# A change to a kernel

A Trainium2 kernel in Tile for eight cores. Each change is traced through the code before it is run; then its result is given, and at the end why.

## The inputs

From the reference program:

~~~python
kernel_name = 'mk_seq_preln_d2_jaxref_r8_d79041'
~~~

The reference program's inputs, by name, type and shape, before any split over the cores:

~~~text
L0_attn_x: bfloat16 [1, 2048, 128]
L0_attn_Wq: bfloat16 [128, 128]
L0_attn_Wk: bfloat16 [128, 128]
L0_attn_Wv: bfloat16 [128, 128]
L0_attn_Wo: bfloat16 [128, 128]
L0_ffn_router_w: bfloat16 [8, 128]
L0_ffn_gate_w: bfloat16 [8, 352, 128]
L0_ffn_up_w: bfloat16 [8, 352, 128]
L0_ffn_down_w: bfloat16 [8, 128, 352]
L1_attn_w_qkv: bfloat16 [128, 3072]
L1_attn_w_conv: bfloat16 [16, 1, 13, 1]
L1_attn_w_fc: bfloat16 [1024, 128]
L1_attn_b_fc: bfloat16 [128]
L1_ffn_gate_w: bfloat16 [8, 128]
L1_ffn_wg: bfloat16 [8, 64, 128]
L1_ffn_wu: bfloat16 [8, 64, 128]
L1_ffn_wd: bfloat16 [8, 128, 64]
L1_ffn_sg: bfloat16 [64, 128]
L1_ffn_su: bfloat16 [64, 128]
L1_ffn_sd: bfloat16 [128, 64]
~~~

## The kernel

This version passes the check below. Parts that the changes do not touch are left out, as marked.

~~~python
import numpy as np
import ml_dtypes
import concourse.bass as bass
from concourse import mybir
BF = mybir.dt.bfloat16
FH = mybir.dt.float16
F32 = mybir.dt.float32
ACT = mybir.ActivationFunctionType
ALU = mybir.AluOpType
AX = mybir.AxisListType
LNEXP = "natural_log_exp_and_others"
GROUPS = [list(range(8))]
# ... lines 13 to 26 left out
def _tables():
    b = ml_dtypes.bfloat16
    sl = _slopes()
# ... lines 30 to 34 left out
    hi = al.astype(b).astype(np.float32)
    mid = (al - hi).astype(b).astype(np.float32)
    lo = (al - hi - mid).astype(b).astype(np.float32)
# ... lines 38 to 65 left out
def kernel(tc, ins, outs):
    nc = tc.nc
    out = outs[0]
    V, S, G, T = nc.vector, nc.scalar, nc.gpsimd, nc.tensor
# ... lines 70 to 78 left out
    ):
        def ps(shape, dt=F32, tag="ps", bufs=6, name="pst"):
            return pp.tile(shape, dt, tag=tag, bufs=bufs, name=name)
        def acc(shape, dt=F32, name="acc"):
            return pp.tile(shape, dt, tag="acc", bufs=2, name=name)
        def st(shape, dt, name):
            return sb.tile(shape, dt, name=name)
        def rt(shape, dt, tag, bufs):
            return sb.tile(shape, dt, name=tag, tag=tag, bufs=bufs)
        def mm(o, l, r, start=True, stop=True):
            T.matmul(o, lhsT=l, rhs=r, start=start, stop=stop, skip_group_check=True)
# ... lines 90 to 92 left out
        wl0 = st([128, 4, 128], BF, "wl0")
        for i, n in enumerate(("Wq", "Wk", "Wv")):
            S.dma_start(out=wl0[:, i, :], in_=ins["L0_attn_" + n][:, :])
        cb = st([128, 704], BF, "cb")
        S.dma_start(out=cb[:], in_=cb_d[:, :])
# ... lines 98 to 104 left out
        gown = st([88, 4, 128], BF, "gown")
        uown = st([88, 4, 128], BF, "uown")
        for t, n in ((gown, "gate"), (uown, "up")):
# ... lines 108 to 110 left out
        chh = st([128, 288], FH, "chh")
# ... lines 112 to 116 left out
        nc.sync.dma_start(out=wl0[:, 3, :], in_=ins["L0_attn_Wo"][:, :])
# ... lines 118 to 136 left out
        rselh = st([16, 256], FH, "rselh")
# ... lines 138 to 141 left out
        identf = st([128, 128], F32, "identf")
        G.memset(identf[:], 1.0)
# ... lines 144 to 156 stand in the diff
        qp = qk[:, :, 0:16, :]
        kp = qk[:, :, 16:32, :]
        V.memset(qk[:, 0:2, 0:16, 24:32], 0.0)
        V.memset(qk[:, 0:2, 0:16, 25:29], 1.0)
        vaug = st([128, 3, 16, 17], FH, "vaug")
# ... lines 162 to 164 left out
        i13 = st([64, 64], F32, "i13")
        V.tensor_scalar(i13[:], identf[0:64, 0:64], 3.25, None, op0=ALU.mult)
        blk4 = st([128, 4], F32, "blk4")
        for hh in range(4):
            G.memset(blk4[32 * hh : 32 * hh + 32, :], 0.0)
            G.memset(blk4[32 * hh : 32 * hh + 32, hh : hh + 1], 1.0)
        abd = st([64, 64], F32, "abd")
        V.memset(abd[:], 0.0)
        xna = st([128, 2, 132], FH, "xna")
        V.memset(xna[:, :, 128:132], 1.0)
        vz = st([1, 128], FH, "vz")
        V.memset(vz[:], 0.0)
        vph = st([16, 148], FH, "vph")
        V.memset(vph[:], 0.0)
        wa_own = st([128, 1088], BF, "wa_own")
        V.memset(wa_own[96:128, 960:1088], 0.0)
        G.tensor_copy(qk[:, :, 16:32, 24:32], kconst)
        for t in range(13):
            if t == 6:
                G.tensor_scalar(vph[:, t : t + 1], wcv[:, 12 - t : 13 - t], 1.0, None, op0=ALU.add)
            else:
                G.tensor_copy(vph[:, t : t + 1], wcv[:, 12 - t : 13 - t])
        nc.sync.dma_start(out=vpad[0:127].unsqueeze(0), in_=vz[0:1, 0:127])
        nc.sync.dma_start(out=vpad[127:2367].rearrange("(h n) -> h n", h=16), in_=vph[:, 0:140])
        band = st([128, 16, 140], FH, "band")
        vsrc = bass.AP(tensor=vpad[:].tensor, offset=0, ap=[[1, 128], [1, 2240]])
        nc.sync.dma_start(out=band[:].rearrange("p h n -> p (h n)"), in_=vsrc)
        jrev = st([128, 128], FH, "jrev")
# ... lines 193 to 198 stand in the diff
        wb_own = st([128, 512], FH, "wb_own")
        wb = st([128, 8, 512], FH, "wb")
        wc_own = st([128, 256], BF, "wc_own")
        wc = st([128, 8, 256], BF, "wc")
        xe_own = st([128, 16], FH, "xe_own")
        xT = st([128, 8, 16], FH, "xT")
        a2a_own = st([64, 8, 130], F32, "a2a_own")
        a2a = st([64, 8, 130], F32, "a2a")
        g_own = st([128, 128], FH, "g_own")
        gall = st([128, 8, 128], FH, "gall")
# ... lines 209 to 214 left out
        ) as cc:
# ... lines 216 to 221 left out
            def warm(n, cols=512):
                w_ = ps([128, 512], name="warm")
                for _ in range(n):
                    mm(w_[:, 0:cols], ident[:], zer[:, 0:cols])
            qkvT = st([128, 3, 128], BF, "qkvT")
            fown = st([128, 2, 128], FH, "fown")
            shT = st([128, 2, 128], BF, "shT")
# ... lines 229 to 248 stand in the diff
            def b_qkvT():
                tp = ps([128, 4, 128], BF, name="tp")
                for i in range(3):
                    T.transpose(tp[:, i, :], qkvw[:, i, :], ident[:])
                T.transpose(tp[:, 3, :], wl0[:, 3, :], ident[:])
                S.copy(qkvT[:], tp[:, 0:3, :])
                S.copy(woT[:], tp[:, 3, :])
            def b_m():
                for hp in range(2):
                    m_ps = ps([128, 256], name="m_ps")
                    r = slice(64 * hp, 64 * hp + 64)
                    mm(m_ps[:, 0:128], qkvT[r, 0, :], qkvT[r, 1, :], start=True)
                    mm(m_ps[:, 128:256], qkvT[r, 1, :], qkvT[r, 0, :], start=False)
                    S.activation(wb_own[:, 256 * hp : 256 * hp + 256], m_ps[:], ACT.Copy, scale=0.125)
                allgather(1, wb, wb_own)
            def b_f():
                for hp in range(2):
                    f_ps = ps([128, 128], name="f_ps")
                    r = slice(64 * hp, 64 * hp + 64)
                    mm(f_ps[:], qkvT[r, 2, :], wfc[r, :])
                    S.copy(fown[:, hp, :], f_ps[:])
            def b_wc():
                tp = ps([128, 4, 128], BF, name="tp")
                T.transpose(tp[:, 0, :], f1w[:], ident[:])
                T.transpose(tp[:, 1, :], shw[:], ident[:])
                T.transpose(tp[0:64, 2, :], wds[:, 0, :], ident[:])
                T.transpose(tp[64:128, 2, :], wds[:, 0, :], ident[:])
                T.transpose(tp[0:64, 3, :], wds[:, 1, :], ident[:])
                f1T = st([128, 256], BF, "f1T")
# ... lines 278 to 283 stand in the diff
                S.copy(shT[:, 0, :], c_ps[:, 128:256])
                allgather(2, wc, wc_own)
            def b_rw():
# ... lines 287 to 293 stand in the diff
                o_ps = ps([128, 8], name="wr_ps")
                mm(o_ps[:], wof[:], rwT[:, 0:8])
                S.copy(wr0[:], o_ps[:])
                S.copy(xTf[:], xTb[:, 0:2, :].rearrange("p a b -> p (a b)"))
            def b_th():
                th_ps = ps([128, 16, 12], name="th_ps")
                mm(th_ps[:, :, 0:6], rselh[:, 0:128], band[0:16, :, 128:134])
                mm(th_ps[:, :, 6:12], rselh[:, 128:256], band[0:16, :, 122:128])
                S.copy(th[:], th_ps[:])
            def ln_stats(a, name):
# ... lines 304 to 308 left out
                S.activation(lnv[:], mv[:, 1:2], ACT.Ln, bias=epsc[:])
                rstd = st([128, 1], F32, name + "_rstd")
# ... lines 311 to 316 stand in the diff
            wT = st([128, 384], BF, "wT")
            V.tensor_copy(wT[:], w_ps[:])
# ... lines 319 to 321 left out
            S.copy(wch[:], wc_ps[:])
            x_ps = ps([128, 3, 128], BF, name="x_ps")
            for c in range(3):
                T.transpose(x_ps[:, c, :], x3[:, c, :], ident[:])
# ... lines 326 to 335 left out
            V.tensor_scalar(thr[:], mv0[:, :, 1], 1e-5, 1e-12, op0=ALU.add, op1=ALU.mult)
            V.tensor_scalar(qk[:, 2, 16:32, 28], qk[:, 2, 16:32, 24], vt[:, 1:2], None, op0=ALU.mult)
            r_pss = []
            for c in range(3):
                r_ps = ps([128, 48, 8], name="r_ps")
                r_pss.append(r_ps)
# ... lines 342 to 346 left out
            qT2 = st([128, 2, 4, 128], BF, "qT2")
            sq, ss, sc, qh = [st([128, 3, 32, 8], F32, "sq"), st([128, 3, 32], F32, "ss"), st([128, 3, 32], F32, "sc"), st([128, 3, 32, 8], F32, "qh")]
            def tr4(src, dst, eng):
                tp = ps([128, 4, 128], BF, name="tp")
# ... lines 351 to 358 stand in the diff
                S.activation(sc[:, c], ss[:, c], ACT.Ln)
                S.activation(sc[:, c], sc[:, c], ACT.Exp, scale=-0.5)
                V.tensor_tensor(qh[:, c], r_pss[c][:, 0:32, :], sc[:, c].unsqueeze(2).broadcast_to((128, 32, 8)), op=ALU.mult)
            ln0 = st([128, 3], F32, "ln0")
            rstd0 = st([128, 3], F32, "rstd0")
            for c in range(3):
                S.copy(qk[:, c, :, 0:8], qh[:, c])
                G.tensor_copy(kp[:, c, :, 8:16], qk[:, c, 16:32, 0:8])
                if c < 2:
                    G.tensor_copy(qp[:, c, :, 16:24], qk[:, c, 0:16, 0:8])
                V.tensor_tensor(kp[:, c, :, 16:24], qh[:, c, 16:32, :], kp[:, c, :, 0:8], op=ALU.subtract)
                if c < 2:
# ... lines 371 to 387 stand in the diff
                    mm(edge, ident[:], msk64.unsqueeze(1).broadcast_to((128, 2, 2, 32)), stop=False)
                    tiles.append((hh, s_ps))
                for gi in range(2):
                    g = 2 * g2 + gi
                    for I in range(4):
                        for hh, s_ps in tiles:
                            r = slice(32 * hh, 32 * hh + 32)
                            keys = kT[r, g, c : c + 2, :].rearrange("p a b -> p (a b)")
                            T.matmul(
# ... lines 397 to 409 stand in the diff
                tiles = []
                late = g2 == 1 or hp == 1
                for hh in (2 * hp, 2 * hp + 1):
                    s_ps = ps([128, 2, 2, 128], name="st_ps")
                    if not late:
                        mm(s_ps[:], ident[:], tri.unsqueeze(1).broadcast_to((128, 2, 2, 128)), stop=False)
                    tiles.append((hh, s_ps))
                for gi in range(2):
                    g = 2 * g2 + gi
                    for seg in range(2):
                        for hh, s_ps in tiles:
                            r = slice(32 * hh, 32 * hh + 32)
                            mm(s_ps[:, gi, seg, :], kT[r, g, c + seg, :], qT2[r, c, g, :], start=(late and gi == 0 and seg == 0), stop=(gi == 1))
                for k, (hh, s_ps) in enumerate(tiles):
                    pT = rt([128, 2, 2, 128], FH, "pT", 6)
                    if late:
                        pe = rt([128, 2, 2, 128], FH, "pe", 3) if g2 == 1 else rt([128, 2, 2, 128], F32, "pe32", 3)
                        S.activation(pe[:], s_ps[:], ACT.Exp)
                    else:
                        S.activation(pT[:], s_ps[:], ACT.Exp)
                    eng = (engs or (G, V))[k] if g2 == 1 else G
                    if not late:
                        pass
                    elif eng is G:
                        G.affine_select(out=pT[:, :, 0, :], in_=pe[:, :, 0, :], pattern=[[0, 2], [-1, 128]], compare_op=ALU.is_ge, fill=0.0, base=0, channel_multiplier=1)
                        G.affine_select(out=pT[:, :, 1, :], in_=pe[:, :, 1, :], pattern=[[0, 2], [1, 128]], compare_op=ALU.is_ge, fill=0.0, base=-1, channel_multiplier=-1)
                    else:
                        V.tensor_tensor(pT[:], pe[:], win.unsqueeze(1).broadcast_to((128, 2, 2, 128)), op=ALU.min)
                    pend.append((c, g2, hh, pT))
            seen = set()
            def pv(n):
                for _ in range(n):
                    c, g2, hh, pT = pend.pop(0)
                    for gi in range(2):
                        h = 4 * (2 * g2 + gi) + hh
# ... lines 445 to 478 stand in the diff
            msk = st([128, 2, 8], BF, "msk")
            mT = st([8, 256], BF, "mT")
            def post(c):
# ... lines 482 to 486 left out
                S.copy(oh[:], o_ps[:, :, 0:8])
                of = st([128, 16, 8], F32, f"of{c}")
                V.tensor_tensor(of[:], oh[:], o_ps[:, :, 8:16], op=ALU.add)
                V.tensor_tensor(of[:], of[:], rden[:].unsqueeze(2).broadcast_to((128, 16, 8)), op=ALU.mult)
                yield
                oT_ps = ps([128, 128], name="oT_ps")
                T.transpose(oT_ps[:], of[:].rearrange("p a b -> p (a b)"), identf[:])
                oT = st([128, 128], F32, f"oT{c}")
                V.tensor_copy(oT[:], oT_ps[:])
                yield
# ... lines 497 to 501 left out
                V.tensor_tensor(x1[:, c, :], a_ps[:], x3[:, c, :], op=ALU.add)
# ... lines 503 to 506 left out
                yield
                mT_ps = ps([8, 128], BF, name="mT_ps")
                T.transpose(mT_ps[:], msk[:, c, :], ident[:])
                V.tensor_copy(mT[:, cs], mT_ps[:])
                V.tensor_scalar(xn2[:, c, :], x1[:, c, :], mv[:, 0:1], rstd[:], op0=ALU.subtract, op1=ALU.mult)
                yield
                t_ps = ps([128, 128], BF, name="t_ps")
# ... lines 514 to 530 stand in the diff
            pv(2)
            xm = st([128, 2, 8, 128], BF, "xm")
            xmm = st([128, 2, 8, 128], BF, "xmm")
            y_pss = []
            quads = []
            for e4 in range(2):
                quads.append(([(e, j) for e in (4 * e4, 4 * e4 + 1) for j in range(2)], 128))
                quads.append(([(e, j) for e in (4 * e4 + 2, 4 * e4 + 3) for j in range(2)], 128))
                quads.append(([(e, 2) for e in range(4 * e4, 4 * e4 + 4)], 96))
            work = [(c, u, m) for c in range(2) for u, m in quads]
            gs, hbs = {}, {}
            def gmm(i):
                c, units, m = work[i]
                g_ps = ps([128, 4, 128], name="g_ps")
                for k, (e, j) in enumerate(units):
# ... lines 546 to 549 left out
            def umm(i):
                c, units, m = work[i]
                u_ps = ps([128, 4, 128], name="u_ps")
                for k, (e, j) in enumerate(units):
                    mm(u_ps[0:m, k, :], wa[:, e, 352 + 128 * j : 352 + 128 * j + m], xm[:, c, e, :], start=(k == 0))
                hb = rt([128, 4, 128], BF, "hb", 5)
                V.tensor_tensor(hb[0:m], u_ps[0:m], gs[i][0:m], op=ALU.mult)
                hbs[i] = hb
            def down(i):
                c, units, m = work[i]
                if i % 6 == 0:
                    y_pss.append(acc([128, 128], name="y_ps"))
                for k, (e, j) in enumerate(units):
# ... lines 563 to 565 left out
                    )
            def xmask(c, e4):
# ... lines 568 to 596 stand in the diff
                down(i - 3)
            S.preload_act_table_set(LNEXP)
# ... lines 599 to 604 left out
            xnT = st([128, 256], FH, "xnT")
            xrT = st([128, 2, 128], FH, "xrT")
            sts = []
            for c in range(2):
                V.tensor_tensor(x2[:, c, :], y_pss[c][:], x1[:, c, :], op=ALU.add)
            for c in range(2):
                sts.append(ln_stats(x2[:, c, :], f"l1{c}"))
            for c in range(2):
                V.tensor_scalar(xna[:, c, 0:128], x2[:, c, :], sts[c][0][:, 0:1], sts[c][1][:], op0=ALU.subtract, op1=ALU.mult)
            e_ps = ps([128, 16], name="e_ps")
            for c in range(2):
                mm(e_ps[:], xna[:, c, 0:128], selm[:, 16 * c : 16 * c + 16], start=(c == 0), stop=(c == 1))
            V.tensor_copy(xe_own[:], e_ps[:])
            allgather(3, xT, xe_own)
            G.tensor_tensor(x2b[:], x2[:], bfc[:].unsqueeze(1).broadcast_to((128, 2, 128)), op=ALU.add)
            xt_ps = ps([128, 2, 128], FH, name="xt_ps")
            xr_ps = ps([128, 2, 128], name="xr_ps")
            for c in range(2):
                T.transpose(xt_ps[:, c, :], xna[:, c, 0:128], identh[:])
                mm(xr_ps[:, c, :], xna[:, c, 0:128], jrev[:])
            S.copy(xnT[:], xt_ps[:].rearrange("p a b -> p (a b)"))
            S.copy(xrT[:], xr_ps[:])
            xl = xT[:, :, 12:16]
            ko_ps = ps([128, 2, 32], name="ko_ps")
            for hp in range(2):
                mm(ko_ps[:, hp, :], wb_own[:, 256 * hp + 128 : 256 * hp + 256], xl)
            xlc = st([128, 32], FH, "xlc")
            V.tensor_copy(xlc[:].rearrange("p (a b) -> p a b", a=8), xl)
            ko = st([128, 2, 32], FH, "ko")
            S.copy(ko[:], ko_ps[:])
            k_ps = ps([128, 16, 32], name="k_ps")
            q_ps = ps([128, 16, 32], name="q_ps")
# ... lines 637 to 639 left out
            KT = st([128, 16, 32], FH, "KT")
# ... lines 641 to 643 left out
            for hp in range(2):
                mm(s2o[32 * hp : 32 * hp + 32, :], xlc[:], ko[:, hp, :])
            s2 = ps([128, 4, 32], name="s2")
            for hh in range(4):
                mm(s2[32 * hh : 32 * hh + 32, :, :], xlc[:], KT[:].rearrange("p (g a) k -> p g a k", a=4)[:, :, hh, :])
            for h in range(16):
# ... lines 650 to 656 stand in the diff
            s3s = []
            def s3_mm():
                for g2 in range(2):
                    s3 = ps([128, 2, 256], name="s3")
                    for k in range(2):
                        g = 2 * g2 + k
                        mm(s3[:, k, :], QT[:, 128 * g : 128 * g + 128], xnT[:])
                    s3s.append(s3)
            def s3_max(g2):
                V.tensor_reduce(nm3[:, 2 * g2 : 2 * g2 + 2], s3s[g2][:], axis=AX.X, op=ALU.max, negate=True)
# ... lines 667 to 693 stand in the diff
            V.tensor_tensor(e2t[:], s2[:], m2[:].unsqueeze(2).broadcast_to((128, 4, 32)), op=ALU.subtract)
            S.activation(e2t[:], e2t[:], ACT.Exp)
            nmo = st([64, 1], F32, "nmo")
            V.tensor_reduce(nmo[:], s2o[:], axis=AX.X, op=ALU.max, negate=True)
# ... lines 698 to 711 stand in the diff
                r = slice(32 * hp, 32 * hp + 32)
                V.tensor_scalar(abd[r, r], eo[r, :], ro[r, 0:1], None, op0=ALU.mult)
            at_ps = ps([64, 64], name="at_ps")
            T.transpose(at_ps[:], abd[:], identf[0:64, 0:64])
            cm = st([128, 1], F32, "cm")
            V.tensor_reduce(cm[:], cs_ps[:], axis=AX.X, op=ALU.max)
            dg = st([128, 128], F32, "dg")
# ... lines 719 to 724 stand in the diff
            mm(y0_ps[:], atb[:], atb[:])
            cmax = st([64, 1], F32, "cmax")
            V.tensor_reduce(cmax[:], cb_ps[:], axis=AX.X, op=ALU.max)
            cinv = st([64, 1], F32, "cinv")
            V.reciprocal(cinv[:], cmax[:])
            fin = {}
# ... lines 731 to 783 stand in the diff
            s1s, t1s, d1s = {}, {}, {}
            def s1_mm(c):
# ... lines 786 to 789 left out
            def s1_max(c):
                m1 = st([128, 16], F32, f"m1_{c}")
                V.tensor_reduce(m1[:], s1s[c][:], axis=AX.X, op=ALU.max)
                d1s[c] = m1
            def s1_exp(c):
# ... lines 795 to 798 left out
            def s1_sum(c):
                d1_ = st([128, 16], F32, f"d1c_{c}")
# ... lines 801 to 820 stand in the diff
            def comb_w():
                mx = st([64, 1], F32, "mx")
                V.tensor_reduce(mx[:], a2a[:, :, 129], axis=AX.X, op=ALU.min)
                S.activation(wr[:], a2a[:, :, 129], ACT.Exp, bias=mx[:], scale=-1.0)
            def comb(r_):
                if r_ == 0:
                    V.tensor_scalar(uc[:], a2a[:, 0, 0:129], wr[:, 0:1], None, op0=ALU.mult)
                else:
                    V.scalar_tensor_tensor(uc[:], in0=a2a[:, r_, 0:129], scalar=wr[:, r_ : r_ + 1], in1=uc[:], op0=ALU.mult, op1=ALU.add)
            def comb_n():
                rl = st([64, 1], F32, "rl")
                V.reciprocal(rl[:], uc[:, 128:129])
# ... lines 833 to 850 stand in the diff
                    run(bg[k_])
            Zt = fin["Zt"]
            zu_ps = ps([128, 64], name="zu_ps")
            mm(zu_ps[:], un[:], Zt[:])
            zu = st([128, 64], FH, "zu")
            V.tensor_copy(zu[:], zu_ps[:])
            g_ps = ps([128, 128], name="g_ps2")
            for k in range(4):
                hp = k % 2
# ... lines 860 to 870 stand in the diff
            xx3 = st([128, 2, 128], F32, "xx3")
            xf3 = st([128, 2, 128], F32, "xf3")
            xb3 = st([128, 2, 128], BF, "xb3")
            xxT = acc([128, 256], name="xxT")
            for c in range(2):
                mm(xxT[:, 128 * c : 128 * c + 128], x2b[:, c, :], identf[:], start=(c == 0), stop=False)
            sts = []
            yas = []
            for c in range(2):
                ya_ps = ps([128, 128], name="ya_ps")
                for r_ in range(8):
                    mm(ya_ps[:], acT[:, r_ // 2, 128 * c : 128 * c + 128], gall[:, r_, :], start=(r_ == 0), stop=(r_ == 7))
                yas.append(ya_ps)
            for r_ in range(8):
                mm(xxT[:], gall[:, r_, :], acT[:, r_ // 2, :], start=False, stop=(r_ == 7))
            for c in range(2):
# ... lines 887 to 893 stand in the diff
                mm(l3_ps[:, c, :], xf3[:, c, :], rwT[:, 8:16])
            gps, ups, shp = [], [], []
            sh_ps = ps([128, 2, 128], name="sh_ps")
            for c in range(2):
                g_ = ps([128, 8, 64], name="g_")
                mm(g_[:], xb3[:, c, :], wc[:, :, 0:64])
                gps.append(g_)
            for c in range(2):
                u_ = ps([128, 8, 64], name="u_")
                mm(u_[:], xb3[:, c, :], wc[:, :, 64:128])
                ups.append(u_)
                mm(sh_ps[:, c, :], xb3[:, c, :], shT[:, 0, :], start=(c == 0))
# ... lines 906 to 912 left out
            for c in range(2):
                V.tensor_scalar(hr[:, c : c + 1], sts[c][1][:], 0.5, None, op0=ALU.mult)
            for c in range(2):
                S.activation(th3[:, c, :], dl[:, c, :], ACT.Tanh, scale=hr[:, c : c + 1])
                V.max(top[:, c, :], dl[:, c, :])
            sg = st([128, 2, 9, 64], BF, "sg1")
            for c in range(2):
                S.activation(sg[:, c, 0:8, :], gps[c][:], ACT.Silu, scale=sts[c][1][:])
                S.activation(sg[:, c, 8, :], sh_ps[:, c, 0:64], ACT.Silu, scale=sts[c][1][:])
            den = st([128, 2, 8], F32, "den")
            V.tensor_scalar(den[:], th3[:], -1.0, 1.0, op0=ALU.mult, op1=ALU.add)
            V.reciprocal(den[:], den[:])
            e3 = st([128, 2, 8], F32, "e3")
            V.scalar_tensor_tensor(e3[:], in0=th3[:], scalar=1.0, in1=den[:], op0=ALU.add, op1=ALU.mult)
            es = st([128, 2], F32, "es")
            V.tensor_reduce(es[:], e3[:], axis=AX.X, op=ALU.add)
# ... lines 929 to 932 left out
            for c in range(2):
                V.tensor_tensor(es[:, c : c + 1], es[:, c : c + 1], sts[c][1][:], op=ALU.mult)
                V.scalar_tensor_tensor(cw[:, c, :], in0=dl[:, c, :], scalar=top[:, c, 1:2], in1=e3[:, c, :], op0=ALU.is_ge, op1=ALU.mult)
                V.tensor_scalar(cw[:, c, :], cw[:, c, :], es[:, c : c + 1], None, op0=ALU.mult)
            hTs = []
            for c in range(2):
                V.tensor_tensor(uw[:, c, 0:8, :], ups[c][:], cw[:, c, :].unsqueeze(2).broadcast_to((128, 8, 64)), op=ALU.mult)
                V.tensor_scalar(uw[:, c, 8, :], sh_ps[:, c, 64:128], sts[c][1][:], None, op0=ALU.mult)
                V.tensor_tensor(h1[:, c], uw[:, c], sg[:, c], op=ALU.mult)
                h_ps = ps([128, 5, 128], BF, name="h_ps")
                hf = h1[:, c].rearrange("p a b -> p (a b)")
                for j in range(5):
# ... lines 945 to 953 stand in the diff
                hT = hTs[c]
                mm(f_ps[:], hT[0:64, 4, :], shT[0:64, 1, :], start=True, stop=False)
                for j in range(4):
                    mm(f_ps[:], hT[:, j, :], wdm[:, j, :], start=False, stop=(j == 3))
                V.tensor_tensor(y_own[c][:], f_ps[:], xx3[:, c, :], op=ALU.add)
                allgather(6 + c, yall[c], y_own[c])
                nc.sync.dma_start(out=out[0].rearrange("(r c p) d -> c p r d", r=8, c=2)[c], in_=yall[c][:])
~~~

## The check

Each version is built for the chip and then run in the instruction-level simulator with its race detector on. The run must end, and the outputs must be finite and agree with the reference within bounds. A version can fail by a data race, a semaphore race, a deadlock, NaN or inf, wrong values, a read of memory that it has not written, or a refusal by the build. The simulator fills memory that was never written with NaN and refuses most reads of bytes that still belong to an earlier tile. Tile gives a tile its slot at its first write; tiles of one tag take their slots in the order in which the code first writes them, while other ready work may be reordered; a deadlock over slots is found when the kernel is built.

## Change 1, to the kernel above

~~~diff
--- before.py
+++ after.py
@@ -144,13 +144,13 @@
         G.affine_select(out=identf[:], in_=identf[:], pattern=[[1, 128]], compare_op=ALU.is_equal, fill=0.0, base=0, channel_multiplier=-1)
         ident = st([128, 128], BF, "ident")
         V.tensor_copy(ident[:], identf[:])
+        zer = st([128, 512], BF, "zer")
+        V.memset(zer[:], 0.0)
         cen_t = st([128, 128], BF, "cen")
         V.tensor_scalar(cen_t[:], identf[:], -1.0 / 128, None, op0=ALU.add)
         cen = cen_t[:]
         identh = st([128, 128], FH, "identh")
         V.tensor_copy(identh[:], identf[:])
-        zer = st([128, 512], BF, "zer")
-        V.memset(zer[:], 0.0)
         epsc = st([128, 1], F32, "epsc")
         V.memset(epsc[:], 1e-5)
         qk = st([128, 3, 32, 32], BF, "qk")
@@ -193,6 +193,7 @@
         G.memset(jrev[:], 1.0)
         G.affine_select(out=jrev[:], in_=jrev[:], pattern=[[1, 128]], compare_op=ALU.is_equal, fill=0.0, base=-127, channel_multiplier=1)
         sel0 = st([8, 8, 128], BF, "sel0")
+        wof = st([128, 128], F32, "wof")
         G.memset(sel0[:], 1.0)
         G.affine_select(out=sel0[:], in_=sel0[:], pattern=[[1, 8], [0, 128]], compare_op=ALU.is_equal, fill=0.0, base=0, channel_multiplier=-1)
         wa = st([128, 8, 1088], BF, "wa")
@@ -229,20 +230,25 @@
             rwT = st([128, 16], F32, "rwT")
             rwb = st([128, 16], BF, "rwb")
             wr0 = st([128, 8], F32, "wr0")
-            wof = st([128, 128], F32, "wof")
             xTf = st([128, 256], F32, "xTf")
             woT = st([128, 128], F32, "woT")
             th = st([128, 16, 12], FH, "th")
-            def b_gu(t, o):
+            bt = {}
+            def b_gu_t(t, n):
                 tp = ps([128, 352], BF, name="tp")
                 for j in range(4):
                     T.transpose(tp[:, 88 * j : 88 * j + 88], t[:, j, :], ident[0:88, 0:88])
-                S.copy(wa_own[:, o : o + 352], tp[:])
-            def b_down():
+                bt[n] = tp
+            def b_gu_c(n, o):
+                S.copy(wa_own[:, o : o + 352], bt[n][:])
+            def b_down_t():
                 tp = ps([128, 3, 128], BF, name="tp")
                 for j in range(3):
                     m = 96 if j == 2 else 128
                     T.transpose(tp[0:m, j, :], down_own[:, 128 * j : 128 * j + m], ident[:])
+                bt["d"] = tp
+            def b_down_c():
+                tp = bt["d"]
                 S.copy(wa_own[:, 704:960], tp[:, 0:2, :].rearrange("p a b -> p (a b)"))
                 S.copy(wa_own[0:96, 960:1088], tp[0:96, 2, :])
                 allgather(0, wa, wa_own)
@@ -278,6 +284,9 @@
                 S.copy(f1T[:], tp[:, 0:2, :].rearrange("p a b -> p (a b)"))
                 S.copy(wc_own[:, 128:256], tp[:, 2, :])
                 S.copy(shT[0:64, 1, :], tp[0:64, 3, :])
+                bt["f1T"] = f1T
+            def b_wc2():
+                f1T = bt["f1T"]
                 c_ps = ps([128, 256], name="cen_ps")
                 mm(c_ps[:], cen, f1T[:])
                 S.copy(wc_own[:, 0:128], c_ps[:, 0:128])
@@ -287,7 +296,7 @@
                 tp = ps([128, 16], BF, name="tp")
                 T.transpose(tp[:], rw[:], ident[0:16, 0:16])
                 S.copy(rwb[:], tp[:])
-                G.tensor_copy(wof[:], wl0[:, 3, :])
+            def b_rw2():
                 c_ps = ps([128, 16], name="rw_ps")
                 mm(c_ps[:], cen, rwb[:])
                 S.copy(rwT[:], c_ps[:])
@@ -311,6 +320,7 @@
                 S.activation(rstd[:], lnv[:], ACT.Exp, scale=-0.5)
                 return mv, rstd
             warm(6)
+            G.tensor_copy(wof[:], wl0[:, 3, :])
             w_ps = ps([128, 384], BF, name="w_ps")
             for i in range(3):
                 T.transpose(w_ps[:, 128 * i : 128 * i + 128], wl0[:, i, :], ident[:])
@@ -351,8 +361,17 @@
                 for g in range(4):
                     T.transpose(tp[:, g, :], src[:, 4 * g : 4 * g + 4, :], ident[:])
                 (S.copy if eng is S else V.tensor_copy)(dst, tp[:])
+            warm(4)
+            b_gu_t(gown, "g")
+            b_gu_t(uown, "u")
+            warm(3)
             for c in range(3):
                 S.activation(sq[:, c], r_pss[c][:, 0:32, :], ACT.Square)
+            b_gu_c("g", 0)
+            b_gu_c("u", 352)
+            b_down_t()
+            warm(4)
+            for c in range(3):
                 V.tensor_reduce(ss[:, c], sq[:, c], axis=AX.X, op=ALU.add)
                 V.tensor_scalar(ss[:, c], ss[:, c], thr[:, c : c + 1], None, op0=ALU.max)
             for c in range(3):
@@ -371,17 +390,16 @@
                     V.tensor_tensor(qp[:, c, :, 8:16], qh[:, c, 0:16, :], qp[:, c, :, 0:8], op=ALU.subtract)
             S.activation(ln0[:], mv0[:, :, 1], ACT.Ln, bias=epsc[:])
             S.activation(rstd0[:], ln0[:], ACT.Exp, scale=-0.5)
-            warm(5)
+            b_down_c()
             tr4(kp[:, 0], kT[:, :, 0, :], S)
             tr4(qp[:, 0], qT1[:, 0], V)
             tr4(kp[:, 1], kT[:, :, 1, :], V)
             for c in range(3):
                 S.activation(vaug[:, c, :, 0:8], r_pss[c][:, 32:48, :], ACT.Copy, scale=rstd0[:, c : c + 1])
-            b_gu(gown, 0)
-            b_gu(uown, 352)
             nm = st([128, 2, 16], F32, "nm")
-            def max_pair(c, g2, hp):
-                tiles = []
+            mts = {}
+            def max_mm(c, g2, hp):
+                tiles = mts[c, g2, hp] = []
                 for hh in (2 * hp, 2 * hp + 1):
                     s_ps = ps([128, 2, 160], name="s_ps")
                     edge = bass.AP(tensor=s_ps[:].tensor, offset=s_ps[:].offset, ap=[s_ps[:].ap[0], [160, 2], [128, 2], [1, 32]])
@@ -397,13 +415,13 @@
                                 s_ps[32 * I : 32 * I + 32, gi, :], lhsT=qT1[r, c, g, 32 * I : 32 * I + 32], rhs=keys[:, 32 * I : 32 * I + 160],
                                 start=False, stop=(gi == 1), skip_group_check=True, tile_position=(32 * hh, 32 * I),
                             )
-                for hh, s_ps in tiles:
+            def max_red(c, g2, hp):
+                for hh, s_ps in mts[c, g2, hp]:
                     h0 = 8 * g2 + hh
                     V.tensor_reduce(nm[:, c, h0 : h0 + 5 : 4], s_ps[:], axis=AX.X, op=ALU.max, negate=True)
             def max_fin(c):
                 V.tensor_copy(qp[:, c, :, 24], nm[:, c, :])
                 V.tensor_tensor(qp[:, c, :, 29], nm[:, c, :], qp[:, c, :, 24], op=ALU.subtract)
-                tr4(qp[:, c], qT2[:, c], V)
             o_pss = [acc([128, 16, 17], name=f"o_ps{c}") for c in range(2)]
             pend = []
             def st_pair(c, g2, hp, engs=None):
@@ -445,34 +463,47 @@
                         for seg in range(2):
                             mm(o_pss[c][:, h, :], pT[:, gi, seg, :], vaug[:, c + seg, h, :], start=c not in seen, stop=True)
                             seen.add(c)
-            max_pair(0, 0, 0)
+            max_mm(0, 0, 0)
+            max_mm(0, 0, 1)
+            max_red(0, 0, 0)
             for c in range(3):
                 V.scalar_tensor_tensor(vaug[:, c, :, 8:16], in0=r_pss[c][:, 32:48, :], scalar=rstd0[:, c : c + 1], in1=vaug[:, c, :, 0:8], op0=ALU.mult, op1=ALU.subtract)
-            max_pair(0, 0, 1)
+            max_mm(0, 1, 0)
+            max_red(0, 0, 1)
+            max_mm(0, 1, 1)
+            max_red(0, 1, 0)
             tr4(kp[:, 2], kT[:, :, 2, :], S)
-            b_down()
-            max_pair(0, 1, 0)
             tr4(qp[:, 1], qT1[:, 1], S)
+            max_red(0, 1, 1)
+            max_fin(0)
             b_qkvT()
-            max_pair(0, 1, 1)
-            max_fin(0)
+            max_mm(1, 0, 0)
+            max_red(1, 0, 0)
+            tr4(qp[:, 0], qT2[:, 0], V)
             b_m()
-            max_pair(1, 0, 0)
+            max_mm(1, 0, 1)
+            max_red(1, 0, 1)
             st_pair(0, 0, 0)
-            b_f()
-            max_pair(1, 0, 1)
+            b_wc()
+            max_mm(1, 1, 0)
+            max_red(1, 1, 0)
             st_pair(0, 0, 1)
             b_rw()
-            pv(1)
-            max_pair(1, 1, 0)
+            max_mm(1, 1, 1)
+            max_red(1, 1, 1)
+            max_fin(1)
             st_pair(0, 1, 0)
+            b_wc2()
             pv(2)
-            max_pair(1, 1, 1)
+            tr4(qp[:, 1], qT2[:, 1], V)
             st_pair(0, 1, 1)
+            b_rw2()
             pv(2)
-            max_fin(1)
-            pv(1)
-            b_wc()
+            st_pair(1, 0, 0)
+            pv(2)
+            b_f()
+            st_pair(1, 0, 1)
+            pv(2)
             x1 = st([128, 2, 128], F32, "x1")
             xn2 = st([128, 2, 128], BF, "xn2")
             xb = st([128, 2, 128], BF, "xb")
@@ -514,17 +545,14 @@
                 T.transpose(t_ps[:], xn2[:, c, :], ident[:])
                 V.tensor_copy(xb[:, c, :], t_ps[:])
                 yield
-            st_pair(1, 0, 0)
-            pv(2)
             p0 = post(0)
             next(p0)
-            st_pair(1, 0, 1)
-            next(p0)
-            pv(2)
             st_pair(1, 1, 0)
             next(p0)
             pv(2)
+            next(p0)
             st_pair(1, 1, 1, (V, V))
+            pv(2)
             next(p0)
             pv(2)
             next(p0)
@@ -568,29 +596,34 @@
                 b_ps = ps([128, 4, 128], name="b_ps")
                 for k in range(4):
                     mm(b_ps[:, k, :], sel0[:, 4 * e4 + k, :], mT[:, 128 * c : 128 * c + 128], start=(k == 0))
+                S.copy(xmm[:, c, 4 * e4 : 4 * e4 + 4, :], b_ps[:])
+            def xmul(c, e4):
                 v_ = slice(4 * e4, 4 * e4 + 4)
-                S.copy(xmm[:, c, v_, :], b_ps[:])
                 V.tensor_tensor(xm[:, c, v_, :], xmm[:, c, v_, :], xb[:, c, :].unsqueeze(1).broadcast_to((128, 4, 128)), op=ALU.mult)
             p1 = post(1)
             next(p1)
             xmask(0, 0)
+            xmask(0, 1)
             next(p1)
+            xmul(0, 0)
             next(p1)
-            b_th()
-            xmask(0, 1)
+            xmul(0, 1)
             S.preload_act_table(ACT.Silu)
             gmm(0)
+            next(p1)
             gmm(1)
-            next(p1)
             umm(0)
             next(p1)
+            xmask(1, 0)
             gmm(2)
             umm(1)
-            xmask(1, 0)
+            xmask(1, 1)
             gmm(3)
+            xmul(1, 0)
             umm(2)
             down(0)
-            xmask(1, 1)
+            xmul(1, 1)
+            b_th()
             for i in range(4, 12):
                 gmm(i)
                 umm(i - 1)
@@ -650,7 +683,6 @@
                 b = 256 * (h % 2)
                 mm(q_ps[:, h, :], wb[:, h // 2, b : b + 128], xl)
             QT = st([128, 512], FH, "QT")
-            S.copy(QT[:], q_ps[:].rearrange("p a b -> p (a b)"))
             nm3 = st([128, 4], F32, "nm3")
             p3 = st([128, 4, 256], FH, "p3")
             p3T = st([128, 2, 512], FH, "p3T")
@@ -667,27 +699,24 @@
                 for k in range(2):
                     g = 2 * g2 + k
                     S.activation(p3[:, g, :], s3s[g2][:, k, :], ACT.Exp, bias=nm3[:, g : g + 1])
-            def s3_tr():
-                for c in range(2):
-                    tp = ps([128, 4, 128], FH, name="tp")
-                    for g in range(4):
-                        T.transpose(tp[:, g, :], p3[:, g, 128 * c : 128 * c + 128], identh[:])
-                    (V.tensor_copy if c else S.copy)(p3T[:, c, :], tp[:].rearrange("p a b -> p (a b)"))
+            def s3_tr(c):
+                tp = ps([128, 4, 128], FH, name="tp")
+                for g in range(4):
+                    T.transpose(tp[:, g, :], p3[:, g, 128 * c : 128 * c + 128], identh[:])
+                S.copy(p3T[:, c, :], tp[:].rearrange("p a b -> p (a b)"))
+            def s3_u(lo, hi):
+                u3 = ps([64, 3, 130], name="u3")
+                for s_ in range(lo, hi):
+                    for c in range(2):
+                        mm(u3[:, s_ - lo, 0:129], p3T[:, c, 64 * s_ : 64 * s_ + 64], xna[:, c, 0:129], start=(c == 0), stop=(c == 1))
+                S.copy(a2a_own[:, lo:hi, 0:129], u3[:, 0 : hi - lo, 0:129])
             def s3_send():
                 mm_ps = ps([64, 4, 2], name="mm_ps")
                 mm(mm_ps[:, :, 0], identf[:, 0:64], nm3[:])
                 mm(mm_ps[:, :, 1], identf[:, 64:128], nm3[:])
-                for i, sl in enumerate(((0, 3), (3, 6), (6, 8))):
-                    u3 = ps([64, 3, 130], name="u3")
-                    for s_ in range(*sl):
-                        for c in range(2):
-                            mm(u3[:, s_ - sl[0], :], p3T[:, c, 64 * s_ : 64 * s_ + 64], xna[:, c, 0:130], start=(c == 0), stop=(c == 1))
-                    n = sl[1] - sl[0]
-                    S.copy(a2a_own[:, sl[0] : sl[1], :], u3[:, 0:n, :])
                 V.tensor_copy(a2a_own[:, :, 129], mm_ps[:].rearrange("p a b -> p (a b)"))
                 inc = cc.remote_dma_broadcast_einops(a2a[:], a2a_own[:], remote_sem=cc.sems[4], rearrange="R p S f -> S p R f")
                 cc.wait_inc(cc.sems[4], inc, acquire=[a2a[:]])
-            s3_mm()
             m2 = st([128, 4], F32, "m2")
             V.tensor_reduce(m2[:], s2[:], axis=AX.X, op=ALU.max)
             e2t = st([128, 4, 32], F32, "e2t")
@@ -698,14 +727,13 @@
             eo = st([64, 32], F32, "eo")
             so = st([64, 1], F32, "so")
             S.activation(eo[:], s2o[:], ACT.Exp, bias=nmo[:], accum_out=so[:])
-            s3_max(0)
+            S.copy(QT[:], q_ps[:].rearrange("p a b -> p (a b)"))
             sm2 = st([128, 4], F32, "sm2")
             V.tensor_reduce(sm2[:], e2t[:], axis=AX.X, op=ALU.add)
             V.reciprocal(sm2[:], sm2[:])
             V.tensor_tensor(e2t[:], e2t[:], sm2[:].unsqueeze(2).broadcast_to((128, 4, 32)), op=ALU.mult)
             cs_ps = ps([128, 4], name="cs_ps")
             mm(cs_ps[:], e2t[:].rearrange("p a b -> p (a b)"), blk4[:])
-            s3_max(1)
             ro = st([64, 1], F32, "ro")
             V.reciprocal(ro[:], so[:])
             for hp in range(2):
@@ -719,6 +747,8 @@
             V.tensor_scalar(dg[:], identf[:], cm[:], None, op0=ALU.mult)
             cb_ps = ps([64, 128], name="cb_ps")
             mm(cb_ps[:], ones32[:], dg[:])
+            s3_mm()
+            s3_max(0)
             atb = st([64, 64], F32, "atb")
             S.copy(atb[:], at_ps[:])
             y0_ps = ps([64, 64], name="y0_ps")
@@ -731,53 +761,61 @@
             def pinv():
                 Y = st([64, 64], F32, "Y0")
                 V.tensor_scalar(Y[:], y0_ps[:], cinv[:, 0:1], None, op0=ALU.mult)
-                y175 = st([64, 64], F32, "y175_0")
-                S.activation(y175[:], Y[:], ACT.Copy, scale=1.75)
                 Zt = st([64, 64], F32, "Zt0")
                 V.tensor_scalar(Zt[:], abd[:], cinv[:, 0:1], None, op0=ALU.mult)
-                pz = None
+                def scaled(Y, it):
+                    y175 = st([64, 64], F32, f"y175_{it}")
+                    y325 = st([64, 64], F32, f"y325_{it}")
+                    if it < 5:
+                        S.activation(y175[:], Y[:], ACT.Copy, scale=1.75)
+                    B0 = st([64, 64], F32, f"B0_{it}")
+                    S.activation(B0[:], Y[:], ACT.Copy, scale=-0.25)
+                    if it < 5:
+                        S.activation(y325[:], Y[:], ACT.Copy, scale=3.25)
+                    return y175, y325, B0
+                def tstep(it, tb_ps, c1):
+                    Tm = st([64, 64], F32, f"Tm_{it}")
+                    V.tensor_tensor(Tm[:], tb_ps[:, 0:64], c1[:], op=ALU.add)
+                    return Tm
                 def zstep(Tm, Zt, it):
                     z_ps = ps([64, 64], name="z_ps")
                     mm(z_ps[:], Tm[:], Zt[:])
                     Zn = st([64, 64], F32, f"Zt_{it}")
                     S.copy(Zn[:], z_ps[:])
                     return Zn
+                pend_t = None
                 for it in range(6):
                     last = it == 5
                     y2_ps = ps([64, 64], name="y2_ps")
                     mm(y2_ps[:], Y[:], Y[:])
+                    y175, y325, B0 = scaled(Y, it)
                     Y2 = st([64, 64], F32, f"Y2_{it}")
                     S.copy(Y2[:], y2_ps[:])
-                    B1 = st([64, 64], F32, f"B1_{it}")
                     if not last:
+                        B1 = st([64, 64], F32, f"B1_{it}")
                         V.scalar_tensor_tensor(B1[:], in0=y2_ps[:], scalar=-0.25, in1=y175[:], op0=ALU.mult, op1=ALU.add)
-                    if pz is not None:
-                        Zt = zstep(pz, Zt, it - 1)
+                        d1 = st([64, 64], F32, f"d1_{it}")
+                        V.scalar_tensor_tensor(d1[:], in0=y2_ps[:], scalar=-3.75, in1=y325[:], op0=ALU.mult, op1=ALU.add)
+                    if pend_t is not None:
+                        Tm = tstep(*pend_t)
+                    c1 = st([64, 64], F32, f"c1_{it}")
+                    G.tensor_scalar(c1[:], Y[:], -3.75, None, op0=ALU.mult)
+                    G.tensor_tensor(c1[:], c1[:], i13[:], op=ALU.add)
                     yield
-                    B0 = st([64, 64], F32, f"B0_{it}")
-                    V.tensor_scalar(B0[:], Y[:], -0.25, None, op0=ALU.mult)
                     tb_ps = ps([64, 128], name="tb_ps")
                     if not last:
                         mm(tb_ps[:, 64:128], Y2[:], B1[:])
-                        d1 = st([64, 64], F32, f"d1_{it}")
-                        V.tensor_scalar(d1[:], Y[:], 3.25, None, op0=ALU.mult)
-                        V.scalar_tensor_tensor(d1[:], in0=y2_ps[:], scalar=-3.75, in1=d1[:], op0=ALU.mult, op1=ALU.add)
                     mm(tb_ps[:, 0:64], Y2[:], B0[:])
                     if not last:
                         Yn = st([64, 64], F32, f"Y_{it}")
                         V.tensor_tensor(Yn[:], tb_ps[:, 64:128], d1[:], op=ALU.add)
-                        y175 = st([64, 64], F32, f"y175_{it + 1}")
-                        S.activation(y175[:], Yn[:], ACT.Copy, scale=1.75)
-                    c1 = st([64, 64], F32, f"c1_{it}")
-                    V.scalar_tensor_tensor(c1[:], in0=Y[:], scalar=-3.75, in1=i13[:], op0=ALU.mult, op1=ALU.add)
-                    V.scalar_tensor_tensor(c1[:], in0=y2_ps[:], scalar=1.75, in1=c1[:], op0=ALU.mult, op1=ALU.add)
-                    Tm = st([64, 64], F32, f"Tm_{it}")
-                    V.tensor_tensor(Tm[:], tb_ps[:, 0:64], c1[:], op=ALU.add)
-                    pz = Tm
-                    if not last:
                         Y = Yn
+                    V.scalar_tensor_tensor(c1[:], in0=Y2[:], scalar=1.75, in1=c1[:], op0=ALU.mult, op1=ALU.add)
+                    if pend_t is not None:
+                        Zt = zstep(Tm, Zt, it - 1)
+                    pend_t = (it, tb_ps, c1)
                     yield
-                fin["Zt"] = zstep(pz, Zt, 5)
+                fin["Zt"] = zstep(tstep(*pend_t), Zt, 5)
                 yield
             a1 = st([128, 3, 16, 32], FH, "a1")
             acT = st([128, 4, 256], FH, "acT")
@@ -801,20 +839,24 @@
                 V.tensor_reduce(d1_[:], t1s[c][:], axis=AX.X, op=ALU.add)
                 V.reciprocal(d1_[:], d1_[:])
                 G.tensor_tensor(a1[:, c], t1s[c][:], d1_[:].unsqueeze(2).broadcast_to((128, 16, 32)), op=ALU.mult)
-            def convgen():
-                for g2 in range(2):
-                    c_ps = ps([128, 2, 256], name="c_ps")
-                    for gi in range(2):
-                        for hh in range(4):
-                            h = 4 * (2 * g2 + gi) + hh
-                            o_ = c_ps[32 * hh : 32 * hh + 32, gi, :]
-                            mm(o_[:, 0:134], a1[:, 0, h, :], band[:, h, 6:140], start=(gi == 0), stop=False)
-                            mm(o_[:, 122:256], a1[:, 1, h, :], band[:, h, 0:134], start=False, stop=False)
-                            mm(o_[:, 0:6], a1[:, 2, h, :], th[:, h, 0:6], start=False, stop=False)
-                            mm(o_[:, 250:256], a1[:, 2, h, :], th[:, h, 6:12], start=False, stop=(gi == 1))
-                            if hh % 2 == 1:
-                                yield
-                    S.copy(acT[:, 2 * g2 : 2 * g2 + 2, :], c_ps[:])
+            c_pss = []
+            def conv_main(g2):
+                c_ps = ps([128, 2, 256], name="c_ps")
+                c_pss.append(c_ps)
+                for gi in range(2):
+                    for hh in range(4):
+                        h = 4 * (2 * g2 + gi) + hh
+                        o_ = c_ps[32 * hh : 32 * hh + 32, gi, :]
+                        mm(o_[:, 0:134], a1[:, 0, h, :], band[:, h, 6:140], start=(gi == 0), stop=False)
+                        mm(o_[:, 122:256], a1[:, 1, h, :], band[:, h, 0:134], start=False, stop=False)
+            def conv_halo(g2):
+                for gi in range(2):
+                    for hh in range(4):
+                        h = 4 * (2 * g2 + gi) + hh
+                        o_ = c_pss[g2][32 * hh : 32 * hh + 32, gi, :]
+                        mm(o_[:, 0:6], a1[:, 2, h, :], th[:, h, 0:6], start=False, stop=False)
+                        mm(o_[:, 250:256], a1[:, 2, h, :], th[:, h, 6:12], start=False, stop=(gi == 1))
+                S.copy(acT[:, 2 * g2 : 2 * g2 + 2, :], c_pss[g2][:])
             un = st([64, 128], F32, "un")
             wr = st([64, 8], F32, "wr")
             uc = st([64, 129], F32, "uc")
@@ -833,18 +875,18 @@
                 V.tensor_scalar(un[:], uc[:, 0:128], rl[:, 0:1], None, op0=ALU.mult)
             L = lambda f, *a: (lambda: f(*a))
             bg = [
-                [s3_tr],
-                [s3_send],
-                [L(s1_mm, 0), L(s1_mm, 1), L(s1_mm, 2)],
-                [L(s1_max, 0)],
-                [L(s1_exp, 0)],
-                [L(s1_max, 1)],
-                [comb_w, L(s1_sum, 0)],
-                [L(comb, 0), L(comb, 1), L(s1_exp, 1)],
-                [L(comb, 2), L(comb, 3)],
-                [L(comb, 4), L(comb, 5), L(s1_sum, 1)],
-                [L(comb, 6), L(comb, 7)],
-                [comb_n],
+                [L(s3_max, 1)],
+                [L(s3_tr, 0), L(s3_tr, 1)],
+                [L(s1_mm, 0), L(s1_max, 0)],
+                [L(s3_u, 0, 3), L(s3_u, 3, 6)],
+                [L(s1_exp, 0), L(s3_u, 6, 8), s3_send],
+                [L(s1_mm, 1), L(s1_max, 1)],
+                [L(s1_sum, 0)],
+                [L(s1_exp, 1), L(s1_mm, 2)],
+                [comb_w, L(s1_max, 2)],
+                [L(comb, 0), L(comb, 1), L(comb, 2)],
+                [L(s1_sum, 1), L(comb, 3)],
+                [L(comb, 4), L(comb, 5), L(comb, 6), L(comb, 7), comb_n],
             ]
             for k_, _ in enumerate(pinv()):
                 if k_ < len(bg):
@@ -860,11 +902,12 @@
                 mm(g_ps[32 * k : 32 * k + 32, :], zu[:, 32 * hp : 32 * hp + 32], fown[:, hp, :])
             V.tensor_scalar(g_own[:], g_ps[:], vt[:, 2:3], None, op0=ALU.mult)
             allgather(5, gall, g_own)
-            s1_max(2)
             s1_exp(2)
+            conv_main(0)
             s1_sum(2)
-            for _ in convgen():
-                pass
+            conv_main(1)
+            conv_halo(0)
+            conv_halo(1)
             wdm = st([128, 4, 128], BF, "wdm")
             G.tensor_copy(wdm[0:64], wc[0:64, 0:8:2, 128:256])
             G.tensor_copy(wdm[64:128], wc[64:128, 1:8:2, 128:256])
@@ -887,7 +930,7 @@
                 V.tensor_tensor(xx3[:, c, :], yas[c][:], x2b[:, c, :], op=ALU.add)
                 sts.append(ln_stats(xx3[:, c, :], f"ln4{c}"))
             S.preload_act_table(ACT.Silu)
-            S.copy(xb3[:], xxT[:].rearrange("p (a b) -> p a b", a=2))
+            V.tensor_copy(xb3[:], xxT[:].rearrange("p (a b) -> p a b", a=2))
             V.tensor_copy(xf3[:], xxT[:].rearrange("p (a b) -> p a b", a=2))
             l3_ps = ps([128, 2, 8], name="l3_ps")
             for c in range(2):
@@ -945,9 +988,11 @@
                     m = 64 if j == 4 else 128
                     T.transpose(h_ps[0:m, j, :], hf[:, 128 * j : 128 * j + m], ident[:])
                 hT = st([128, 5, 128], BF, f"hT{c}")
+                if c == 0:
+                    S.copy(hT[:, 0:4, :], h_ps[:, 0:4, :])
+                else:
+                    V.tensor_copy(hT[:, 0:4, :], h_ps[:, 0:4, :])
                 S.copy(hT[0:64, 4, :], h_ps[0:64, 4, :])
-                S.copy(hT[:, 2:4, :], h_ps[:, 2:4, :])
-                V.tensor_copy(hT[:, 0:2, :], h_ps[:, 0:2, :])
                 hTs.append(hT)
             for c in range(2):
                 f_ps = ps([128, 128], name="f_ps3")
~~~

### Trace

1. Hunks in order.
 - `zer` and its memset move up.
 - `wof` is declared earlier, and its Pool copy moves from `b_rw` to just after `warm(6)`.
 - `b_gu` and `b_down` split into transpose halves (`_t`) and copy halves (`_c`), joined by dict `bt`. `b_wc` and `b_rw` each split in two.
 - `warm` calls are added around the `sq` activations; `max_pair` splits into `max_mm` and `max_red`; the qT2 transpose leaves `max_fin`.
 - The `st_pair`/`pv`/`post` order changes. `xmask` splits off `xmul`; `b_th` moves later.
 - `QT` copy, `s3_mm` and `s3_max` move. `s3_tr` takes a column; `s3_u` leaves `s3_send` and writes columns 0:129.
 - `pinv` is re-pipelined with `pend_t`, `y325` and a Pool `c1`. `convgen` becomes `conv_main` plus `conv_halo`, and `bg` is reordered.
 - `xb3` goes to Vector; the `hT` copies are divided differently.

2. Names and first writers. `zer` is set before any `warm`. `wof` is written by `G.tensor_copy(wof[:], wl0[:, 3, :])`, after the sync DMA into `wl0[:, 3, :]`, and is read in `b_rw2`; both sides are SBUF, so Pool may do it. `rwb` is written in `b_rw`, called two pairs before `b_rw2`. `bt["g"]`, `bt["u"]`, `bt["d"]` and `bt["f1T"]` are each set by a half called before its reader. `wr0`, `xTf` and `rwT` are done before `post(0)` starts.

3. Does each send still see a full source? `wa_own` 0:352 and 352:704 come from `b_gu_c`, 704:1088 from `b_down_c` with the early memset for rows 96:128, and only then `allgather(0, ...)`. `wc_own[:, 128:256]` is copied in `b_wc`, `0:128` in `b_wc2`, and the send closes `b_wc2`. The order of sends stays 0, 1, 2. The body of `allgather` is left out; its calls keep their indices.

4. PSUM slots early: tag "ps" has 6 and "acc" 2, which fills the 8 banks. At `warm(4)` three `r_ps` are live. With warm, g and u the count is 6; `warm(3)` takes the first warm tile's slot, whose only users are matmuls already issued. `b_down_t` needs a seventh tile if all linger, but warm tiles drain alone, and g frees at `b_gu_c`, behind three Square activations that need only `r_ps`. Tile d is held to `b_down_c`: 3 + d + one `tr4` tile = 5.

5. Can `max_mm(0,0,0)` and `max_mm(0,0,1)` back to back lock up? Three `r_ps` plus tiles a, b, c make 6, so d must wait. The slot comes from `max_red(0,0,0)` on a, coded after d's edge matmul. That reduce reads matmuls for a and b, all coded before c and d, and nothing in front of it on Vector needs d. So the wait has no cycle; the `r_ps` follow through the `vaug` subtract. In code order at most four score tiles overlap after that, with `tr4` tiles passing through.

6. Are the transposed operands right at each read? `qT1[:, 0]` is taken before `max_fin(0)` alters lane 24, and `qT1[:, 1]` before `max_fin(1)`. `kT` slice 2 is written before `max_mm(1,0,0)`, which reads slices 1 and 2. `tr4(qp[:, 0], qT2[:, 0], V)` stands after `max_fin(0)` and before `st_pair(0,0,0)`; `qT2[:, 1]` stands after `max_fin(1)` and before `st_pair(1,0,0)`. All four `nm` reduces of a chunk precede its `max_fin`.

7. `pend` and the 6 `pT` buffers. Each `st_pair` adds 2.
 - Chunk 0: 2, 4, 6; pv gives 4; (0,1,1) 6, pv 4; (1,0,0) 6, pv 4; (1,0,1) 6, pv 4. Four pops of 2 empty exactly the 8 entries of chunk 0, so `post(0)` reads a complete `o_pss[0]`.
 - Chunk 1: (1,1,0) 6, pv 4; (1,1,1) 6, pv 4, pv 2, then the final `pv(2)` gives 0, before `post(1)`.
 The peak is 6 with 6 buffers. `next(p0)` occurs five times, matching the five printed yields; so does `next(p1)`.

8. Masks. `xmask(0,*)` reads `mT[:, 0:128]`, written in p0's fourth part; `xmul(0,*)` needs `xb[:, 0]` from the fifth. `xmask(1,0)` follows the fifth `next(p1)`. `gmm(0)` to `gmm(2)` read experts 0 to 3, `gmm(3)` experts 4 and 5, all after `xmul(0,1)`; `gmm(6)` comes after both `xmul(1,*)`. `th` is written long before `conv_halo`.

9. Slots around s3: at `s3_mm`, cs, at, cb and two s3 tiles make 5, and `y0_ps` makes 6; cs frees at `cm`, whose reduce is coded earlier. `QT` is copied ahead of `s3_mm`, and `q_ps` is released there.

10. Does column 129 of `a2a_own` still get written? `s3_u` covers 0:129 for slices 0:3, 3:6 and 6:8; `V.tensor_copy(a2a_own[:, :, 129], ...)` covers the rest before the send. `nm3` has all four columns, since `s3_max(1)` is in `bg[0]`. In `u3` the later starts clear bits of the bank, but per the Trainium skill's PSUM page `first_mm` clears bits and not data, and each slice is finished before the next starts.

11. `pinv` by hand. it=0: Y2 = Y², B1 = 1.75Y − 0.25Y², d1 = 3.25Y − 3.75Y²; Pool forms c1 = −3.75Y + 3.25I from the old Y. Second half: tb right = Y2·B1, Yn = that + d1, tb left = −0.25Y³, c1 gains 1.75·Y2. it=1: `tstep(0, tb_ps, c1)` gives T of iteration 0, and `zstep` applies it to `Zt`. Middle it=3: T of 2 is applied as `Zt_2`. it=5: `y175` and `y325` are declared but neither written nor read, so they take no slot; after the loop T of 5 goes in. The polynomial and order equal the old ones. Pool touches only SBUF (`Y`, `c1`, `i13`); each Vector op has at most one PSUM input.

12. The held `tb_ps` across a yield: with `bg[3]`, tb, one s1 and two u3 tiles are 4. With `bg[7]`, s1 of chunk 2 stays until `s1_exp(2)`; with tb, y2 and z still at most 5. Thirteen yields run all 12 lists. `comb_w` at 8 follows `s3_send` at 4; `s1_sum(1)` at 10 follows `s1_exp(1)` at 7. The bodies of `s1_mm` and `s1_exp` are partly left out.

13. Does splitting the convolution break accumulation? For g2=0, hh=0, gi=0: `o_[:, 0:134]` starts and clears that quadrant's bank bits; 122:256 adds on 122:134 and overwrites beyond. gi=1 comes later with clear bits and overwrites. No start follows in that quadrant of the bank, so the halos at 0:6 and 250:256 find set bits and add. The last, hh=3, uses its own quadrant. `a1[:, 2]` is produced by `s1_sum(2)` before `conv_halo(0)`.

14. Tail. Vector reads PSUM `xxT` into bf16 SBUF, which is legal. `hT[:, 0:4, :]` and `hT[0:64, 4, :]` cover exactly what was written and what the matmuls read. SBUF growth is five 256-byte `y325` tiles or little more; the total cannot be formed.

15. Weighing: no fault followed. The riskiest new access is the fourth score tile asking for a seventh slot in `max_mm(0,0,1)`; `max_red(0,0,0)`, dependent only on earlier matmuls, closes it. The forecast is that the version passes, with the left-out s1 bodies as the remaining doubt.

Verdict before the run: it passes the check (chance of passing: 87 in 100).

### Result

The version passed the check.

## Why change 1 passed

A near version was refused by the build:

~~~text
ValueError: I-1352: Engine Pool is invalid for TensorScalarPtr instruction. Must be DVE. A scalar_tensor_tensor runs only on the Vector engine (DVE), and the compiler refuses the program. Use nc.vector.scalar_tensor_tensor
~~~

From that version to this one:

~~~diff
--- before.py
+++ after.py
@@ -800,6 +800,6 @@
                         Tm = tstep(*pend_t)
                     c1 = st([64, 64], F32, f"c1_{it}")
-                    G.scalar_tensor_tensor(c1[:], in0=Y[:], scalar=-3.75, in1=i13[:], op0=ALU.mult, op1=ALU.add)
-                    G.scalar_tensor_tensor(c1[:], in0=Y2[:], scalar=1.75, in1=c1[:], op0=ALU.mult, op1=ALU.add)
+                    G.tensor_scalar(c1[:], Y[:], -3.75, None, op0=ALU.mult)
+                    G.tensor_tensor(c1[:], c1[:], i13[:], op=ALU.add)
                     yield
                     tb_ps = ps([64, 128], name="tb_ps")
@@ -811,4 +811,5 @@
                         V.tensor_tensor(Yn[:], tb_ps[:, 64:128], d1[:], op=ALU.add)
                         Y = Yn
+                    V.scalar_tensor_tensor(c1[:], in0=Y2[:], scalar=1.75, in1=c1[:], op0=ALU.mult, op1=ALU.add)
                     if pend_t is not None:
                         Zt = zstep(Tm, Zt, it - 1)
~~~

The rule comes from the message: `scalar_tensor_tensor` "runs only on the Vector engine (DVE)", and the build refuses it on Pool. The place that could most easily have broken is the new Pool work on `c1` in `pinv`. The near version put two `G.scalar_tensor_tensor` calls there and got no program.

This version splits the first into `G.tensor_scalar(c1[:], Y[:], -3.75, None, op0=ALU.mult)` and `G.tensor_tensor(c1[:], c1[:], i13[:], op=ALU.add)`. The unchanged kernel already uses both forms on Pool, for `vph` and for `a1`. The second call became `V.scalar_tensor_tensor(c1[:], in0=Y2[:], ...)`, placed after `Yn` is formed and before `pend_t` stores `c1`. Its operands are the SBUF tiles `Y2` and `c1`. The two Pool calls use only the SBUF tiles `Y`, `i13` and `c1`, so Pool is never asked to touch PSUM, which the Trainium skill's PSUM page forbids.

The values agree: `c1` is still −3.75Y + 3.25I + 1.75Y². `Tm` for an iteration is now formed one trip later by `tstep(*pend_t)`, from the stored `tb_ps` and `c1`. The last one is formed in `fin["Zt"]`.

The other exposed place is the PSUM slots in `max_mm(0, 0, 1)`, which `max_red(0, 0, 0)` releases.

The trace in hindsight. The forecast was right. Steps 5, 7, 11 and 13 carry it: slots, `pT` buffers, `pinv` algebra and the PSUM start flags. Step 11 checked only Pool's memory ("Pool touches only SBUF"). It did not ask which instructions Pool may run, the rule that stopped the near version.

Step 6 miscounts when it says "All four `nm` reduces": a chunk has four `max_red` calls of two reduces each, so eight, and all of them do precede its `max_fin`.

Steps 3 and 12 rested partly on left-out bodies (`allgather`, `s1_mm`, `s1_exp`). The result settles, for the simulator, the slot, race and accumulation doubts. No run on the chip is shown.

To carry over. When arithmetic moves from the Vector engine to Pool, check for each moved call both that its operands are in SBUF and that Pool accepts that instruction; here `tensor_scalar` and `tensor_tensor` build and `scalar_tensor_tensor` does not.
